# A change to a kernel

A Trainium2 kernel in raw Bass. Each change is traced through the code before it is run; then its result is given, and at the end why.

## The inputs

The reference program's inputs, by name, type and shape:

~~~text
x: float32 [64, 128, 384]
adj: float32 [64, 128, 128]
L0_gnn_W_left: float32 [2, 384, 384]
L0_gnn_W_right: float32 [2, 384, 384]
L0_gnn_W_lin: float32 [2, 384, 384]
L0_gnn_b_lin: float32 [2, 384]
L0_gnn_ln_a: float32 [2, 384]
L0_gnn_ln_b: float32 [2, 384]
L1_gnn_Wl: float32 [2, 384, 384]
L1_gnn_bl: float32 [2, 384]
L1_gnn_Ws: float32 [2, 384, 384]
L1_gnn_bs: float32 [2, 384]
L1_gnn_Wr: float32 [2, 384, 384]
L1_gnn_br: float32 [2, 384]
L1_gnn_ln_w: float32 [2, 384]
L1_gnn_ln_b: float32 [2, 384]
L2_gnn_Wq: float32 [384, 384]
L2_gnn_Wk: float32 [384, 384]
L2_gnn_Wv: float32 [384, 384]
L2_gnn_bv: float32 [384]
L2_gnn_Wo: float32 [384, 384]
L2_gnn_bo: float32 [384]
L3_gnn_W_left: float32 [384, 384]
L3_gnn_b_left: float32 [384]
L3_gnn_W_self: float32 [384, 384]
L3_gnn_b_self: float32 [384]
L3_gnn_W_right: float32 [384, 384]
L3_gnn_b_right: float32 [384]
L3_gnn_gamma: float32 [384]
L3_gnn_beta: float32 [384]
~~~

## The kernel

This version passes the check below. Parts that the changes do not touch are left out, as marked.

~~~python
from contextlib import ExitStack
import concourse.bass as bass
from concourse import mybir
F32 = mybir.dt.float32
F32R = mybir.dt.float32r
ALU = mybir.AluOpType
ACT = mybir.ActivationFunctionType
AX_X = mybir.AxisListType.X
B, S, H = 64, 128, 384
P = 128
KC = H // P
GB = 2
NIT = B // (2 * GB)
HE = H + 2
BN = 6
# ... lines 16 to 22 left out
    def sb(self, name, shape, dt=F32):
        return self.ctx.enter_context(self.nc.sbuf_tensor(self.prefix + name, [P] + shape, dt))
    def ps(self, name, shape):
        return self.ctx.enter_context(self.nc.psum_tensor(self.prefix + name, [P] + shape, F32))
    def sem(self, name):
        self.sems.append(self.nc.alloc_semaphore(self.prefix + name))
        return self.sems[-1]
class Shared:
    SLOTS = 6
    def __init__(self, nc, ctx):
        sb = lambda name, shape: ctx.enter_context(nc.sbuf_tensor(name, [P] + shape, F32))
# ... lines 34 to 40 left out
        self.xin = [sb(f"xin{p}", [GB, H]) for p in range(2)]
        self.adjin = [sb(f"adjin{p}", [GB, S]) for p in range(2)]
        self.o = [sb(f"o{p}", [GB, H]) for p in range(2)]
        self.x_loaded = [nc.alloc_semaphore(f"x_loaded{p}") for p in range(2)]
        self.adj_loaded = [nc.alloc_semaphore(f"adj_loaded{p}") for p in range(2)]
        self.stored = [nc.alloc_semaphore(f"stored{p}") for p in range(2)]
# ... lines 47 to 73 left out
def first(it):
    return isinstance(it, int) and it == 0
# ... lines 76 to 87 left out
def split_product(pe, out, his, los, rhis, rlos, first=True, close=True, late=None):
# ... lines 89 to 99 left out
def after(eng, sem, count):
    if not isinstance(count, int) or count > 0:
        eng.wait_ge(sem, count)
def gat_phase(nc, x_in, adj, b_lin, ln_a, ln_b, ln_a_cols, ln_b_cols, shared, weights, next_weights, next_adj, x_out, adj_t_out):
# ... lines 104 to 106 left out
    with ExitStack() as ctx:
# ... lines 108 to 120 left out
        xin, adjin, o = shared.xin, shared.adjin, shared.o
        x_loaded, adj_loaded, stored = shared.x_loaded, shared.adj_loaded, shared.stored
        base = shared.enter()
        xres = [m.sb(f"xres{p}", [GB, H]) for p in range(2)]
        adj_t = [m.sb(f"adj_t{p}", [GB, S]) for p in range(2)]
        masks = [m.sb(f"masks{p}", [GB, 2, S]) for p in range(2)]
        h_f = m.sb("h_f", [KC, GB, S])
        h_hi = [m.sb(f"h_hi{p}", [KC, GB, S], F32R) for p in range(2)]
        h_lo = [m.sb(f"h_lo{p}", [KC, GB, S], F32R) for p in range(2)]
# ... lines 130 to 153 left out
        ystats = m.sb("ystats", [GB, BN])
        ymv = [m.sb(f"ymv{p}", [GB, 2]) for p in range(2)]
        yv = m.sb("yv", [GB])
        yr = [m.sb(f"yr{p}", [GB]) for p in range(2)]
# ... lines 158 to 161 left out
        c_loaded = m.sem("c_loaded")
# ... lines 163 to 167 left out
        xin_free = [m.sem(f"xin_free{p}") for p in range(2)]
        tp_ready = m.sem("tp_ready")
        f_ready = m.sem("f_ready")
        hh_ready = m.sem("hh_ready")
        h_ready = m.sem("h_ready")
# ... lines 173 to 181 left out
        a_ready = m.sem("a_ready")
# ... lines 183 to 199 left out
        yst_ready = m.sem("yst_ready")
        ymv_ready = m.sem("ymv_ready")
        yv_ready = m.sem("yv_ready")
        yr_ready = m.sem("yr_ready")
        o_ready = m.sem("o_ready")
# ... lines 205 to 211 left out
        def next_of(it, k):
            return (it, (k + 1) // 2, (k + 1) % 2) if k < n - 1 else (it + 1, 0, 0)
# ... lines 214 to 265 left out
        def _(pool):
            pool.wait_ge(c_loaded, 16 * 6)
            def open_visit(it, l, p, v):
                if l == 0:
                    pool.wait_ge(adjt_ready, 2 * it + p + 1)
                    pool.sem_inc(pool_gate, 1)
                    pool.affine_select(out=masks[p][:, :, 0, :], in_=adj_t[p][:], compare_op=ALU.is_ge, fill=0.0,
                                       base=0, pattern=[[0, GB], [-1, S]], channel_multiplier=1)
                    pool.affine_select(out=masks[p][:, :, 1, :], in_=adjin[p][:], compare_op=ALU.is_gt, fill=0.0,
                                       base=0, pattern=[[0, GB], [1, S]], channel_multiplier=-1).then_inc(mask_ready, 1)
# ... lines 276 to 291 left out
            def half(it, k, has_prev, has_next):
                v = n * it + k
                pi, pl, pp = prev_of(it, k)
                ni, nl, np_ = next_of(it, k)
# ... lines 296 to 314 left out
        def _(act):
# ... lines 316 to 319 left out
            def open_visit(it, l, p, v):
                act.wait_ge(tp_ready, v + 1)
                if l == 0:
                    act.wait_ge(adjt_stored[p], 16 * it + 16)
                    act.activation(adj_t[p][:], tp[:, :, H:512], ACT.Copy).then_inc(adjt_ready, 1)
                    for b in range(GB):
                        i = act.activation(h_f[:, :, b, :], tp[:, b, 0:H].rearrange("p (c s) -> p c s", c=KC), ACT.Copy)
                else:
                    for c in range(KC):
                        i = act.activation(h_f[:, c], tp[:, :, c * P:(c + 1) * P], ACT.Relu,
                                           bias=b_cols[:, c:c + 1], scale=a_cols[:, c:c + 1])
                i.then_inc(f_ready, 1)
# ... lines 332 to 342 left out
            def keep_x(it, p, v):
                act.wait_ge(x_loaded[p], base + 16 * it + 16)
                act.wait_ge(tp_ready, v + 1)
                after(act, y_ready, 2 * it + p - 1)
                act.activation(xres[p][:], xin[p][:], ACT.Copy).then_inc(xin_free[p], 1)
# ... lines 348 to 352 left out
            def half(it, k, has_prev, has_next):
                v = n * it + k
                pi, pl, pp = prev_of(it, k)
                ni, nl, np_ = next_of(it, k)
# ... lines 357 to 378 left out
        def _(dve):
# ... lines 380 to 429 left out
            def out_stats(it, p):
                g = 2 * it + p
                dve.wait_ge(y_ready, g + 1)
                for b in range(GB):
                    dve.bn_stats(ystats[:, b], y[p][:, b]).then_inc(yst_ready, 1)
            def out_variance(it, p):
                g = 2 * it + p
                dve.wait_ge(yst_ready, GB * (g + 1))
                dve.sem_inc(dve_gate, 1)
                for b in range(GB):
                    dve.bn_aggr(ymv[p][:, b], ystats[:, b]).then_inc(ymv_ready, 1)
                dve.wait_ge(ymv_ready, GB * (g + 1))
                dve.tensor_scalar(yv[:].unsqueeze(2), ymv[p][:, :, 1:2], 1e-5, None, ALU.add).then_inc(yv_ready, 1)
            def output(it, p):
                g = 2 * it + p
                dve.wait_ge(yr_ready, g + 1)
                dve.wait_ge(stored[p], base + 16 * it + 16)
                for b in range(GB):
                    i = dve.tensor_scalar(o[p][:, b], y[p][:, b], ymv[p][:, b, 0:1], yr[p][:, b:b + 1],
                                          ALU.subtract, ALU.mult)
                i.then_inc(o_ready, 1)
            def half(it, k, has_prev, has_next):
                v = n * it + k
                pi, pl, pp = prev_of(it, k)
                ni, nl, np_ = next_of(it, k)
# ... lines 455 to 519 left out
        def _(pe):
            def open_visit(it, l, p, v):
                after(pe, f_ready, v)
                if l == 0:
                    pe.wait_ge(x_loaded[p], base + 16 * it + 16)
                    pe.wait_ge(adj_loaded[p], base + 16 * it + 16)
                    src = xin[p]
                else:
                    pe.wait_ge(tn_ready, v - 1)
                    src = tn
                for b in range(GB):
                    for c in range(KC):
                        i = pe.transpose(tp[:, b, c * P:(c + 1) * P], src[:, b, c * P:(c + 1) * P], ident[:])
                    if l == 0:
                        i = pe.transpose(tp[:, b, H:512], adjin[p][:, b], ident[:])
                i.then_inc(tp_ready, 1)
# ... lines 536 to 577 left out
            def half(it, k, has_prev, has_next):
                v = n * it + k
                l, p = k // 2, k % 2
                ni, nl, np_ = next_of(it, k)
# ... lines 582 to 592 left out
def digcn_phase(nc, x_in, adj_t, b_up, b_self, b_low, ln_g, ln_b, ln_g_cols, ln_b_cols, shared, next_weights, next_adj, x_out):
# ... lines 594 to 597 left out
    with ExitStack() as ctx:
# ... lines 599 to 608 left out
        xin, adjin, o = shared.xin, shared.adjin, shared.o
        x_loaded, adj_loaded, stored = shared.x_loaded, shared.adj_loaded, shared.stored
        base = shared.enter()
        xres = [m.sb(f"xres{p}", [GB, H]) for p in range(2)]
        adj_d = [m.sb(f"adj_d{p}", [GB]) for p in range(2)]
        masks = [m.sb(f"masks{p}", [GB, 2, S]) for p in range(2)]
        h_f = m.sb("h_f", [KC, GB, S])
        h_hi = [m.sb(f"h_hi{p}", [KC, GB, S], F32R) for p in range(2)]
        h_lo = [m.sb(f"h_lo{p}", [KC, GB, S], F32R) for p in range(2)]
# ... lines 618 to 624 left out
        mx = m.sb("mx", [GB])
        nb = m.sb("nb", [GB])
# ... lines 627 to 648 left out
        ystats = m.sb("ystats", [GB, BN])
        ymv = m.sb("ymv", [GB, 2])
        yv = m.sb("yv", [GB])
        yr = [m.sb(f"yr{p}", [GB]) for p in range(2)]
        ynm = [m.sb(f"ynm{p}", [GB]) for p in range(2)]
# ... lines 654 to 657 left out
        c_loaded = m.sem("c_loaded")
# ... lines 659 to 663 left out
        xin_free = [m.sem(f"xin_free{p}") for p in range(2)]
        tp_ready = m.sem("tp_ready")
        f_ready = m.sem("f_ready")
        hh_ready = m.sem("hh_ready")
        h_ready = m.sem("h_ready")
# ... lines 669 to 675 left out
        mx_ready = m.sem("mx_ready")
        nb_ready = m.sem("nb_ready")
# ... lines 678 to 684 left out
        a_ready = m.sem("a_ready")
# ... lines 686 to 701 left out
        yst_ready = m.sem("yst_ready")
        ymv_ready = m.sem("ymv_ready")
        yv_ready = m.sem("yv_ready")
        yr_ready = m.sem("yr_ready")
        ynm_ready = m.sem("ynm_ready")
        o_ready = m.sem("o_ready")
# ... lines 708 to 715 left out
        def next_of(it, k):
            return (it, (k + 1) // 2, (k + 1) % 2) if k < n - 1 else (it + 1, 0, 0)
# ... lines 718 to 761 left out
        def _(pool):
            def open_visit(it, l, p, v):
                if l == 0:
                    pool.wait_ge(adj_loaded[p], base + 16 * it + 16)
                    after(pool, au_ready, v - 1)
                    pool.sem_inc(pool_gate, 1)
                    pool.affine_select(out=masks[p][:, :, 0, :], in_=adjin[p][:], compare_op=ALU.is_gt, fill=0.0,
                                       base=0, pattern=[[0, GB], [-1, S]], channel_multiplier=1)
                    pool.affine_select(out=masks[p][:, :, 1, :], in_=adjin[p][:], compare_op=ALU.is_gt, fill=0.0,
                                       base=0, pattern=[[0, GB], [1, S]], channel_multiplier=-1).then_inc(mask_ready, 1)
# ... lines 772 to 803 left out
            def half(it, k, has_prev, has_next):
                v = n * it + k
                pi, pl, pp = prev_of(it, k)
                ni, nl, np_ = next_of(it, k)
# ... lines 808 to 827 left out
        def _(act):
# ... lines 829 to 832 left out
            def open_visit(l, v):
                act.wait_ge(tp_ready, v + 1)
                if l == 0:
                    for b in range(GB):
                        i = act.activation(h_f[:, :, b, :], tp[:, b, 0:H].rearrange("p (c s) -> p c s", c=KC), ACT.Copy)
                else:
                    for c in range(KC):
                        i = act.activation(h_f[:, c], tp[:, :, c * P:(c + 1) * P], ACT.Relu,
                                           bias=b_cols[:, c:c + 1], scale=g_cols[:, c:c + 1])
                i.then_inc(f_ready, 1)
# ... lines 843 to 854 left out
            def take_self(b, p, v):
                act.wait_ge(pj_ready, JOBS * v + LO_JOBS + b + 1)
                act.activation(vself[:, b], pj[:, (LO_JOBS + b) % RING, 0:H], ACT.Copy,
                               scale=dself[p][:, b:b + 1]).then_inc(self_taken, 1)
            def exps(it, l, p, v):
# ... lines 860 to 862 left out
                if l:
                    act.wait_ge(nb_ready, ML * 2 * it + 2 * (l - 1) + p + 1)
                for b in range(GB):
                    act.activation(e_s[:, b], us[:, 0, b], ACT.Exp, scale=1.0 / TEMPER,
                                   bias=nb[:, b:b + 1] if l else 0.0,
                                   accum_out=esum[p][:, b:b + 1]).then_inc(e_ready, 1)
            def take_transposed(it, l, p):
                c = ML * 2 * it + 2 * (l - 1) + p
                act.wait_ge(et_ready, c + 1)
                act.activation(e_t[:], us[:, 1], ACT.Copy).then_inc(et_taken, 1)
            def take_attention(v):
                act.wait_ge(au_ready, v + 1)
                act.activation(a_hi[:], au[:], ACT.Copy).then_inc(ah_ready, 1)
# ... lines 876 to 881 left out
            def keep_x(it, p, v):
                act.wait_ge(tp_ready, v + 1)
                after(act, y_ready, 2 * it + p - 1)
                act.activation(xres[p][:], xin[p][:], ACT.Copy).then_inc(xin_free[p], 1)
            def output(it, p):
                act.wait_ge(ynm_ready, 2 * it + p + 1)
                act.wait_ge(stored[p], base + 16 * it + 16)
                for b in range(GB):
                    i = act.activation(o[p][:, b], y[p][:, b], ACT.Identity, scale=yr[p][:, b:b + 1], bias=ynm[p][:, b:b + 1])
                i.then_inc(o_ready, 1)
            def half(it, k, has_prev, has_next):
                v = n * it + k
                pi, pl, pp = prev_of(it, k)
                ni, nl, np_ = next_of(it, k)
# ... lines 896 to 937 left out
            act.wait_ge(c_loaded, 16 * CONSTS)
            halves(act, L, half, last)
        @block.vector
        def _(dve):
            dve.memset(v_hi[:, :, :, H:HE].bitcast(F32), 1.0).then_inc(dconst, 1)
            dve.memset(v_lo[:, :, :, H:HE].bitcast(F32), 0.0).then_inc(dconst, 1)
            def split_weights(l):
                for w in range(3 * l, 3 * l + 3):
                    dve.wait_ge(w_hi_done, w + 1)
                    dve.tensor_tensor(w_lo[:, w], raw[:, w], w_hi[:, w].bitcast(F32), ALU.subtract).then_inc(w_ready, 1)
# ... lines 948 to 953 left out
            def open_visit(p, v):
                dve.wait_ge(hh_ready, v + 1)
                dve.tensor_tensor(h_lo[p][:], h_f[:], h_hi[p][:].bitcast(F32), ALU.subtract).then_inc(h_ready, 1)
            def row_max(it, l, p, v):
                c = ML * 2 * it + 2 * (l - 1) + p
                dve.wait_ge(us_ready, v + 1)
                dve.tensor_reduce(mx[:], us[:, 0], AX_X, ALU.max).then_inc(mx_ready, 1)
                dve.wait_ge(mx_ready, c + 1)
                dve.tensor_scalar(nb[:], mx[:], -1.0 / TEMPER, None, ALU.mult).then_inc(nb_ready, 1)
            def diagonal(it, p, v):
# ... lines 964 to 969 left out
                dve.tensor_tensor(dself[p][:], diag[:], adj_d[p][:], ALU.mult).then_inc(d_ready, 1)
            def take_f32(j, l, v):
                dve.wait_ge(pj_ready, JOBS * v + j + 1)
                dve.tensor_tensor(v_f[:, j // 2, j % 2], pj[:, j % RING, 0:H], v_bias[:, 3 * l + j % 2],
                                  ALU.add).then_inc(f32_taken, 1)
            def take_lo(j, v):
                dve.wait_ge(hi_ready, LO_JOBS * v + j + 1)
                dve.tensor_tensor(v_lo[:, j // 2, j % 2, 0:H], v_f[:, j // 2, j % 2],
                                  v_hi[:, j // 2, j % 2, 0:H].bitcast(F32), ALU.subtract).then_inc(lo_ready, 1)
            def take_attention(v):
                dve.wait_ge(ah_ready, v + 1)
                dve.tensor_tensor(a_lo[:], au[:], a_hi[:].bitcast(F32), ALU.subtract).then_inc(a_ready, 1)
            def close_sums(p, v):
                dve.wait_ge(cx_ready, v + 1)
                dve.scalar_tensor_tensor(part[:].unsqueeze(2), esum[p][:].unsqueeze(2), 1e-10, cx[:, :, H:H + 1],
                                         ALU.mult, ALU.add).then_inc(part_ready, 1)
                after(dve, tn_ready, v)
                for b in range(GB):
                    dve.wait_ge(own_ready, GB * v + b + 1)
                    dve.tensor_tensor(cn[:, b], cx[:, b, 0:H], own[:, b], ALU.add).then_inc(cn_ready, 1)
                dve.wait_ge(part_ready, v + 1)
                dve.tensor_tensor(den[:], part[:], dself[p][:], ALU.add).then_inc(den_ready, 1)
                dve.wait_ge(den_ready, v + 1)
                dve.scalar_tensor_tensor(dd[:], den[:], 1e-12, den[:], ALU.mult, ALU.mult).then_inc(dd_ready, 1)
            def close_stats(v):
                for b in range(GB):
                    dve.wait_ge(cn_ready, GB * v + b + 1)
                    dve.bn_stats(stats[:, b], cn[:, b]).then_inc(st_ready, 1)
            def close_variance(v):
                dve.wait_ge(st_ready, GB * (v + 1))
                dve.sem_inc(dve_gate, 1)
                for b in range(GB):
                    dve.bn_aggr(mv[:, b], stats[:, b]).then_inc(mv_ready, 1)
                dve.wait_ge(mv_ready, GB * (v + 1))
                dve.wait_ge(dd_ready, v + 1)
                dve.tensor_tensor(vs[:].unsqueeze(2), mv[:, :, 1:2], dd[:].unsqueeze(2), ALU.add).then_inc(vs_ready, 1)
            def shift(v):
                dve.wait_ge(rr_ready, v + 1)
                dve.scalar_tensor_tensor(nm[:].unsqueeze(2), mv[:, :, 0:1], -1.0, rr[:].unsqueeze(2), ALU.mult,
                                         ALU.mult).then_inc(nm_ready, 1)
            def residual(it, p):
                g = 2 * it + p
                after(dve, o_ready, g - 1)
                dve.wait_ge(xin_free[p], it + 1)
                dve.wait_ge(t3_ready, g + 1)
                dve.scalar_tensor_tensor(y[p][:], t3[:], 0.0, xres[p][:], ALU.max, ALU.add).then_inc(y_ready, 1)
            def out_stats(it, p):
                dve.wait_ge(y_ready, 2 * it + p + 1)
                for b in range(GB):
                    dve.bn_stats(ystats[:, b], y[p][:, b]).then_inc(yst_ready, 1)
            def out_variance(it, p):
                g = 2 * it + p
                dve.wait_ge(yst_ready, GB * (g + 1))
                dve.sem_inc(dve_gate, 1)
                for b in range(GB):
                    dve.bn_aggr(ymv[:, b], ystats[:, b]).then_inc(ymv_ready, 1)
                dve.wait_ge(ymv_ready, GB * (g + 1))
                dve.tensor_scalar(yv[:].unsqueeze(2), ymv[:, :, 1:2], 1e-5, None, ALU.add).then_inc(yv_ready, 1)
            def out_shift(it, p):
                g = 2 * it + p
                dve.wait_ge(yr_ready, g + 1)
                dve.scalar_tensor_tensor(ynm[p][:].unsqueeze(2), ymv[:, :, 0:1], -1.0, yr[p][:].unsqueeze(2), ALU.mult,
                                         ALU.mult).then_inc(ynm_ready, 1)
            def half(it, k, has_prev, has_next):
                v = n * it + k
                l, p = k // 2, k % 2
                pi, pl, pp = prev_of(it, k)
                ni, nl, np_ = next_of(it, k)
# ... lines 1038 to 1071 left out
            def last():
# ... lines 1073 to 1082 left out
                dve.tensor_tensor(t2[:], tn[:], g_row[:].unsqueeze(1).broadcast_to([P, GB, H]), ALU.mult).then_inc(t2_ready, 1)
                dve.wait_ge(t2_ready, g + 1)
                dve.tensor_tensor(t3[:], t2[:], b_row[:].unsqueeze(1).broadcast_to([P, GB, H]), ALU.add).then_inc(t3_ready, 1)
                residual(NIT - 1, 1)
                out_stats(NIT - 1, 1)
                out_variance(NIT - 1, 1)
                out_shift(NIT - 1, 1)
            adjacency_diagonal(0, 0, 0)
            open_visit(0, 0)
            split_weights(0)
            dve.wait_ge(c_loaded, 16 * CONSTS)
            halves(dve, L, half, last)
        @block.tensor
        def _(pe):
            def open_visit(it, l, p, v):
                if l == 0:
                    pe.wait_ge(x_loaded[p], base + 16 * it + 16)
                    src = xin[p]
                else:
                    pe.wait_ge(tn_ready, v - 1)
                    src = tn
                for b in range(GB):
                    for c in range(KC):
                        i = pe.transpose(tp[:, b, c * P:(c + 1) * P], src[:, b, c * P:(c + 1) * P], ident[:])
                i.then_inc(tp_ready, 1)
            def scores(v):
                pe.wait_ge(f_ready, v + 1)
                after(pe, e_ready, GB * v)
                for b in range(GB):
                    for c in range(KC):
                        i = pe.matmul(us[:, 0, b], h_f[:, c, b], h_f[:, c, b], start=(c == 0), stop=(c == KC - 1))
                i.then_inc(us_ready, 1)
            def transpose_exps(it, l, p, v):
                pe.wait_ge(e_ready, GB * (v + 1))
                after(pe, et_taken, ML * 2 * it + 2 * (l - 1) + p)
# ... lines 1118 to 1120 left out
            def project(j, it, l, p, v):
                if j == 0:
                    pe.wait_ge(h_ready, v + 1)
                if j in (1, 2):
                    after(pe, self_taken, GB * (v - 1) + j)
                else:
                    after(pe, f32_taken, LO_JOBS * v + (j - RING + 1 if j else 0))
                b, s = (j // 2, j % 2) if j < LO_JOBS else (j - LO_JOBS, 2)
                if first(it):
                    pe.wait_ge(w_ready, 3 * l + s + 1)
                w = 3 * l + s
                split_product(
                    pe, pj[:, j % RING, 0:H], [h_hi[p][:, c, b] for c in range(KC)], [h_lo[p][:, c, b] for c in range(KC)],
                    [w_hi[:, w, c] for c in range(KC)], [w_lo[:, w, c] for c in range(KC)]).then_inc(pj_ready, 1)
            def attend(v):
                after(pe, cn_ready, GB * v)
                pe.wait_ge(a_ready, v + 1)
                if first(v):
# ... lines 1139 to 1144 left out
            def half(it, k, has_prev, has_next):
                v = n * it + k
                l, p = k // 2, k % 2
                ni, nl, np_ = next_of(it, k)
# ... lines 1149 to 1155 left out
                if has_next:
                    open_visit(ni, nl, np_, v + 1)
                for j in range(4, JOBS):
                    project(j, it, l, p, v)
                attend(v)
            open_visit(0, 0, 0, 0)
            halves(pe, L, half, lambda: None)
def mha_phase(nc, x_in, adj, b_v, b_o, shared, next_weights, next_adj, x_out):
    n = 2
    HEADS = 12
    D = H // HEADS
    R = P // D
    SCALE = float(H) ** -0.5
    HJ = HEADS // 3
    with ExitStack() as ctx:
        m = Memory(nc, ctx, "mh_")
        raw, ident, mhalf_c = shared.raw, shared.ident, shared.mhalf_c
        w_count = list(shared.loads)
        w_hi = m.sb("w_hi", [4, KC, H], F32R)
        w_lo = m.sb("w_lo", [4, KC, H], F32R)
        bv_row = m.sb("bv_row", [H])
        bo_row = m.sb("bo_row", [H])
        xin, adjin, o = shared.xin, shared.adjin, shared.o
# ... lines 1179 to 1208 stand in the diff
        c_loaded = m.sem("c_loaded")
        w_hi_done = m.sem("w_hi_done")
        w_ready = m.sem("w_ready")
# ... lines 1212 to 1218 stand in the diff
        qk_taken = m.sem("qk_taken")
        v_done = m.sem("v_done")
# ... lines 1221 to 1232 stand in the diff
        p_ready = m.sem("p_ready")
        et_done = m.sem("et_done")
        et_taken = m.sem("et_taken")
        av_done = m.sem("av_done")
        oh_ready = m.sem("oh_ready")
        av_taken = m.sem("av_taken")
        wo_done = m.sem("wo_done")
        wo_taken = m.sem("wo_taken")
        yst_ready = m.sem("yst_ready")
# ... lines 1242 to 1247 stand in the diff
            return ra[:, (job + k) % 2, :]
        def e_bank(i):
            return rb[:, (i if i < 3 else i + 1) % 2, :]
        def v_bank():
            return rb[:, 1, :]
        def prev_of(it, k):
            return (it, 0) if k else (it - 1, 1)
        def next_of(it, k):
            return (it, 1) if k == 0 else (it + 1, 0)
        @block.sync
        def _(sp):
            def load_x(it, p, x=x_in, at=None):
                after(sp, xin_free[p], it)
                at = (2 * it + p) * GB if at is None else at
                sp.dma_start(xin[p][:], x[bass.ds(at, GB)].rearrange("b s h -> s b h")).then_inc(x_loaded[p], 16)
            def load_adj(it, p, a=adj, at=None):
                after(sp, a_ready, GB * R * (2 * it + p - 1))
                at = (2 * it + p) * GB if at is None else at
                sp.dma_start(adjin[p][:], a[bass.ds(at, GB)].rearrange("b s t -> s b t")).then_inc(adj_loaded[p], 16)
            def store(it, p):
                sp.wait_ge(o_ready, 2 * it + p + 1)
                g = (2 * it + p) * GB
                sp.dma_start(x_out[bass.ds(g, GB)].rearrange("b s h -> s b h"), o[p][:]).then_inc(stored[p], 16)
            sp.dma_start(bv_row[:], b_v.partition_broadcast(P)).then_inc(c_loaded, 16)
            sp.dma_start(bo_row[:], b_o.partition_broadcast(P)).then_inc(c_loaded, 16)
# ... lines 1273 to 1275 left out
            sp.wait_ge(w_ready, 4)
            shared.load(sp, next_weights)
            with sp.Fori(1, NIT - 1) as it:
                for p in range(2):
                    load_x(it + 1, p)
                    store(it - 1, p)
                    load_adj(it + 1, p)
            for p in range(2):
                sp.wait_ge(stored[p], base + 32)
                load_x(NIT, p, x_out, GB * p)
                store(NIT - 2, p)
                load_adj(NIT, p, next_adj, GB * p)
            for p in range(2):
                store(NIT - 1, p)
        @block.gpsimd
        def _(pool):
            def normalise(b, v):
                pool.wait_ge(rd_ready, GB * v + b + 1)
                for i in range(3):
# ... lines 1295 to 1317 stand in the diff
            def split_weights(*slots):
                for w in slots:
                    act.wait_ge(shared.loaded[w], 16 * w_count[w])
# ... lines 1321 to 1329 stand in the diff
                               ACT.Copy).then_inc(qk_taken, 1)
            def take_e(b, parts, v):
                for i in parts:
                    act.wait_ge(et_done, 3 * (GB * v + b) + i + 1)
                    act.activation(at[:, HJ * i:HJ * (i + 1)], e_bank(3 * b + i).rearrange("p (h s) -> p h s", h=HJ),
                                   ACT.Copy).then_inc(et_taken, 1)
            def take_o(b, k, v):
                act.wait_ge(av_done, GB * v + b + 1)
                act.activation(o_hi[:], a_bank(3 + 3 * b, k)[:, 0:H].rearrange("p (c s) -> p c s", c=KC),
                               ACT.Copy).then_inc(oh_ready, 1)
            def exps(part, b, v):
                if part == 0:
                    act.wait_ge(nb_ready, GB * v + b + 1)
# ... lines 1343 to 1350 stand in the diff
                    take_e(0, (0, 1), v - 1)
                    exps(0, 1, v - 1)
                take_qk(2, k, v)
                if has_prev:
                    take_e(0, (2,), v - 1)
                    exps(1, 1, v - 1)
                    exps(2, 1, v - 1)
                    take_o(0, k, v - 1)
# ... lines 1359 to 1364 stand in the diff
                if has_next:
                    open_visit(1, v + 1, k)
                exps(1, 0, v)
                exps(2, 0, v)
            def last():
                v = n * NIT - 1
                exps(0, 1, v)
# ... lines 1372 to 1396 stand in the diff
            def scale_scores(it, b, p, v):
                dve.wait_ge(adj_loaded[p], base + 16 * it + 16)
                dve.wait_ge(sc_ready, GB * v + b + 1)
                for r in range(R):
                    dve.scalar_tensor_tensor(a_s[b][:, KC * r:KC * (r + 1)], sc[:, r, 0:KC * S].rearrange("p (c s) -> p c s", c=KC),
                                             SCALE, adjin[p][:, b].unsqueeze(1).broadcast_to([P, KC, S]),
# ... lines 1403 to 1427 stand in the diff
                                  o_hi[:].bitcast(F32), ALU.subtract).then_inc(av_taken, 1)
            def add_x(it, b, p, k, v):
# ... lines 1430 to 1477 stand in the diff
                    add_x(pi, 1, pp, k, v - 1)
# ... lines 1479 to 1508 stand in the diff
            def open_visit(it, b, p, v, k):
                if b == 0:
                    pe.wait_ge(x_loaded[p], base + 16 * it + 16)
# ... lines 1512 to 1518 stand in the diff
            def project_qk(c, k, v):
                if first(v):
                    pe.wait_ge(w_ready, 2)
                if c == 0:
                    pe.wait_ge(h_ready, GB * (v + 1))
                elif c == 1:
                    after(pe, wo_taken, GB * (v - 1))
                else:
                    pe.wait_ge(qk_taken, KC * v + 1)
                for w in range(2):
                    i = split_product(
                        pe, a_bank(c, k)[:, w * GB * S:(w + 1) * GB * S],
                        [w_hi[:, w, i, c * P:(c + 1) * P] for i in range(KC)],
                        [w_lo[:, w, i, c * P:(c + 1) * P] for i in range(KC)],
                        [h_hi[:, i].rearrange("p b s -> p (b s)") for i in range(KC)],
                        [h_lo[:, i].rearrange("p b s -> p (b s)") for i in range(KC)])
                i.then_inc(qk_done, 1)
            def project_v(b, v, has_prev):
                if has_prev:
                    pe.wait_ge(et_taken, 6 * (v - 1) + 3 * b + 2)
                else:
                    after(pe, v_taken, GB * v + b)
                if first(v):
                    pe.wait_ge(w_ready, 3)
                split_product(pe, v_bank()[:, 0:H], [h_hi[:, c, b] for c in range(KC)], [h_lo[:, c, b] for c in range(KC)],
                              [w_hi[:, 2, c] for c in range(KC)], [w_lo[:, 2, c] for c in range(KC)]).then_inc(v_done, 1)
            def scores(b, v):
                pe.wait_ge(qk_taken, KC * (v + 1))
                after(pe, a_ready, R * (GB * v + b))
                for c in range(KC):
                    for r in range(R):
# ... lines 1550 to 1552 left out
            def transpose_attention(b, parts, v, projects):
                for i in parts:
                    pe.wait_ge(p_ready, 3 * (GB * v + b) + i + 1)
                    if (b, i) == (0, 0):
                        after(pe, et_taken, 6 * v)
# ... lines 1558 to 1563 left out
                    for h in range(HJ):
                        t = pe.transpose(e_bank(3 * b + i)[:, h * S:(h + 1) * S], a_s[b][:, HJ * i + h], ident[:])
                    t.then_inc(et_done, 1)
            def attend(b, p, k, v, projects):
                pe.wait_ge(et_taken, 6 * v + 3 * b + 3)
                if b == 0:
                    if projects:
                        pe.wait_ge(qk_taken, KC * (v + 1) + 2)
                    else:
                        after(pe, wo_taken, GB * v)
                        after(pe, av_taken, GB * v)
                else:
                    pe.wait_ge(wo_taken, GB * v + 1)
                out = a_bank(3 + 3 * b, k)
                for c in range(KC):
                    for r in range(R):
                        h = R * c + r
# ... lines 1581 to 1583 left out
            def project_out(b, k, v, projects):
                pe.wait_ge(av_taken, GB * v + b + 1)
                if first(v):
# ... lines 1587 to 1589 left out
                split_product(pe, a_bank(4 + 4 * b, k)[:, 0:H], [o_hi[:, c] for c in range(KC)], [o_lo[:, c] for c in range(KC)],
                              [w_hi[:, 3, c] for c in range(KC)], [w_lo[:, 3, c] for c in range(KC)]).then_inc(wo_done, 1)
            def half(it, k, has_prev, has_next):
                v = n * it + k
                pi, pp = prev_of(it, k)
                ni, np_ = next_of(it, k)
# ... lines 1596 to 1603 left out
                if has_prev:
                    attend(0, pp, k, v - 1, True)
# ... lines 1606 to 1609 left out
                if has_next:
                    open_visit(ni, 0, np_, v + 1, k)
# ... lines 1612 to 1614 left out
                if has_prev:
                    attend(1, pp, k, v - 1, True)
# ... lines 1617 to 1675 left out
~~~

## The check

Each version is built for the chip and then run in the instruction-level simulator with its race detector on. The run must end, and the outputs must be finite and agree with the reference within bounds. A version can fail by a data race, a semaphore race, a deadlock, NaN or inf, wrong values, a read of memory that it has not written, or a refusal by the build. The simulator fills memory that was never written with NaN and refuses most reads of bytes that still belong to an earlier tile.

## Change 1, to the kernel above

~~~diff
--- before.py
+++ after.py
@@ -1179,30 +1179,28 @@
         x_loaded, adj_loaded, stored = shared.x_loaded, shared.adj_loaded, shared.stored
         base = shared.enter()
         xres = [m.sb(f"xres{p}", [GB, H]) for p in range(2)]
-        h_f = m.sb("h_f", [KC, GB, S])
         h_hi = m.sb("h_hi", [KC, GB, S], F32R)
         h_lo = m.sb("h_lo", [KC, GB, S], F32R)
         qk = m.sb("qk", [KC, 2, GB, S])
         v_s = [m.sb(f"v_s{p}", [GB, H]) for p in range(2)]
         a_s = [m.sb(f"a_s{b}", [HEADS, S]) for b in range(GB)]
         e_s = [m.sb(f"e_s{b}", [HEADS, S]) for b in range(GB)]
-        mx = [m.sb(f"mx{b}", [HEADS]) for b in range(GB)]
+        nb = [m.sb(f"nb{b}", [HEADS]) for b in range(GB)]
+        a_half = [m.sb(f"a_half{b}", [HEADS, S // 2]) for b in range(GB)]
         mn = [m.sb(f"mn{b}", [HEADS]) for b in range(GB)]
-        nb = [m.sb(f"nb{b}", [HEADS]) for b in range(GB)]
-        zero = [m.sb(f"zero{b}", [HEADS]) for b in range(GB)]
-        pad = [m.sb(f"pad{b}", [HEADS]) for b in range(GB)]
-        keep = [m.sb(f"keep{b}", [HEADS]) for b in range(GB)]
+        low = [m.sb(f"low{b}", [HEADS]) for b in range(GB)]
         esum = [m.sb(f"esum{b}", [HEADS]) for b in range(GB)]
         rec = m.sb("rec", [HEADS])
         rd = [m.sb(f"rd{b}", [HEADS]) for b in range(GB)]
         at = m.sb("at", [HEADS, S])
         o_hi = m.sb("o_hi", [KC, S], F32R)
         o_lo = m.sb("o_lo", [KC, S], F32R)
-        y = m.sb("y", [GB, H])
+        y = [m.sb(f"y{k}", [GB, H]) for k in range(n)]
         ystats = m.sb("ystats", [GB, BN])
-        ymv = m.sb("ymv", [GB, 2])
+        ymv = [m.sb(f"ymv{k}", [GB, 2]) for k in range(n)]
         yv = m.sb("yv", [GB])
         yr = m.sb("yr", [GB])
+        ynm = m.sb("ynm", [GB])
         ra = m.ps("ra", [2, 512])
         rb = m.ps("rb", [2, 512])
         sc = m.ps("sc", [R, 512])
@@ -1212,7 +1210,6 @@
         dve_gate = m.sem("dve_gate")
         xin_free = [m.sem(f"xin_free{p}") for p in range(2)]
         tp_ready = m.sem("tp_ready")
-        f_ready = m.sem("f_ready")
         hh_ready = m.sem("hh_ready")
         h_ready = m.sem("h_ready")
         qk_done = m.sem("qk_done")
@@ -1221,12 +1218,10 @@
         v_taken = m.sem("v_taken")
         sc_ready = m.sem("sc_ready")
         a_ready = m.sem("a_ready")
-        mx_ready = m.sem("mx_ready")
         nb_ready = m.sem("nb_ready")
+        half_ready = m.sem("half_ready")
         mn_ready = m.sem("mn_ready")
-        zero_ready = m.sem("zero_ready")
-        pad_ready = m.sem("pad_ready")
-        keep_ready = m.sem("keep_ready")
+        low_ready = m.sem("low_ready")
         e_ready = m.sem("e_ready")
         rec_ready = m.sem("rec_ready")
         rd_ready = m.sem("rd_ready")
@@ -1242,6 +1237,7 @@
         ymv_ready = m.sem("ymv_ready")
         yv_ready = m.sem("yv_ready")
         yr_ready = m.sem("yr_ready")
+        ynm_ready = m.sem("ynm_ready")
         o_ready = m.sem("o_ready")
         block = ctx.enter_context(nc.Block())
         def a_bank(job, k):
@@ -1295,23 +1291,42 @@
                     heads = slice(HJ * i, HJ * (i + 1))
                     pool.tensor_tensor(a_s[b][:, heads], e_s[b][:, heads],
                                        rd[b][:, heads].unsqueeze(2).broadcast_to([P, HJ, S]), ALU.mult).then_inc(p_ready, 1)
+            def halve(b, v):
+                pool.wait_ge(a_ready, R * (GB * v + b + 1))
+                pool.tensor_tensor(a_half[b][:], a_s[b][:, :, 0:S // 2], a_s[b][:, :, S // 2:S],
+                                   ALU.add).then_inc(half_ready, 1)
+            def keep_x(it, p, v):
+                pool.wait_ge(x_loaded[p], base + 16 * it + 16)
+                pool.wait_ge(tp_ready, GB * (v + 1))
+                after(pool, wo_taken, GB * (v - 1))
+                pool.tensor_tensor(xres[p][:], xin[p][:], bo_row[:].unsqueeze(1).broadcast_to([P, GB, H]),
+                                   ALU.add).then_inc(xin_free[p], 1)
             def out_norm(v):
                 pool.wait_ge(yv_ready, v + 1)
+                after(pool, ynm_ready, v)
                 pool.tensor_tensor(yr[:], yv[:], mhalf_c[:], ALU.pow).then_inc(yr_ready, 1)
             def half(it, k, has_prev, has_next):
                 v = n * it + k
+                ni, np_ = next_of(it, k)
                 if has_prev:
                     normalise(0, v - 1)
                 if not first(it):
                     out_norm(v - 2)
                 if has_prev:
+                    halve(1, v - 1)
                     normalise(1, v - 1)
+                halve(0, v)
+                if has_next:
+                    keep_x(ni, np_, v + 1)
             def last():
                 v = n * NIT - 1
                 normalise(0, v)
                 out_norm(v - 1)
+                halve(1, v)
                 normalise(1, v)
                 out_norm(v)
+            pool.wait_ge(c_loaded, 16 * 2)
+            keep_x(0, 0, 0)
             halves(pool, 1, half, last)
         @block.scalar
         def _(act):
@@ -1321,9 +1336,9 @@
                     act.activation(w_hi[:, w], raw[:, w], ACT.Copy).then_inc(w_hi_done, 1)
             def open_visit(b, v, k):
                 act.wait_ge(tp_ready, GB * v + b + 1)
-                after(act, h_ready, GB * (v - 1) + b + 1)
-                act.activation(h_f[:, :, b, :], a_bank(5 + 2 * b, k)[:, 0:H].rearrange("p (c s) -> p c s", c=KC),
-                               ACT.Copy).then_inc(f_ready, 1)
+                after(act, v_done, GB * v)
+                act.activation(h_hi[:, :, b, :], a_bank(5 + 2 * b, k)[:, 0:H].rearrange("p (c s) -> p c s", c=KC),
+                               ACT.Copy).then_inc(hh_ready, 1)
             def take_qk(c, k, v):
                 act.wait_ge(qk_done, KC * v + c + 1)
                 act.activation(qk[:, c], a_bank(c, k).rearrange("p (w b s) -> p w b s", w=2, b=GB),
@@ -1343,8 +1358,20 @@
                 for h in range(HJ * part, HJ * (part + 1)):
                     act.activation(e_s[b][:, h], a_s[b][:, h], ACT.Exp, bias=nb[b][:, h:h + 1],
                                    accum_out=esum[b][:, h:h + 1]).then_inc(e_ready, 1)
+            def out_variance(k, v):
+                act.wait_ge(ymv_ready, GB * (v + 1))
+                after(act, yr_ready, v)
+                act.activation(yv[:].unsqueeze(2), ymv[k][:, :, 1:2], ACT.Copy, bias=1e-5).then_inc(yv_ready, 1)
+            def output(it, p):
+                act.wait_ge(ynm_ready, 2 * it + p + 1)
+                act.wait_ge(stored[p], base + 16 * it + 16)
+                for b in range(GB):
+                    i = act.activation(o[p][:, b], y[p][:, b], ACT.Identity, scale=yr[:, b:b + 1], bias=ynm[:, b:b + 1])
+                i.then_inc(o_ready, 1)
             def half(it, k, has_prev, has_next):
                 v = n * it + k
+                if not first(it):
+                    out_variance(k, v - 2)
                 take_qk(0, k, v)
                 take_qk(1, k, v)
                 if has_prev:
@@ -1359,6 +1386,8 @@
                     take_e(1, (0, 1, 2), v - 1)
                 if has_next:
                     open_visit(0, v + 1, k)
+                if not first(it):
+                    output(it - 1, k)
                 exps(0, 0, v)
                 if has_prev:
                     take_o(1, k, v - 1)
@@ -1372,25 +1401,23 @@
                 take_e(0, (0, 1, 2), v)
                 exps(1, 1, v)
                 exps(2, 1, v)
+                out_variance(0, v - 1)
                 take_o(0, 0, v)
                 take_e(1, (0, 1, 2), v)
+                output(NIT - 1, 0)
                 take_o(1, 0, v)
+                out_variance(1, v)
+                output(NIT - 1, 1)
             for b in range(GB):
                 open_visit(b, 0, -1)
             split_weights(0, 1, 2, 3)
             halves(act, 1, half, last)
         @block.vector
         def _(dve):
-            def open_visit(b, v):
-                dve.wait_ge(f_ready, GB * v + b + 1)
-                dve.tensor_copy(h_hi[:, :, b], h_f[:, :, b]).then_inc(hh_ready, 1)
+            def open_visit(b, v, k):
                 dve.wait_ge(hh_ready, GB * v + b + 1)
-                dve.tensor_tensor(h_lo[:, :, b], h_f[:, :, b], h_hi[:, :, b].bitcast(F32), ALU.subtract).then_inc(h_ready, 1)
-            def keep_x(it, p, v):
-                dve.wait_ge(x_loaded[p], base + 16 * it + 16)
-                dve.wait_ge(tp_ready, GB * (v + 1))
-                dve.tensor_tensor(xres[p][:], xin[p][:], bo_row[:].unsqueeze(1).broadcast_to([P, GB, H]),
-                                  ALU.add).then_inc(xin_free[p], 1)
+                dve.tensor_tensor(h_lo[:, :, b], a_bank(5 + 2 * b, k)[:, 0:H].rearrange("p (c s) -> p c s", c=KC),
+                                  h_hi[:, :, b].bitcast(F32), ALU.subtract).then_inc(h_ready, 1)
             def take_v(b, p, v):
                 dve.wait_ge(v_done, GB * v + b + 1)
                 dve.tensor_tensor(v_s[p][:, b], v_bank()[:, 0:H], bv_row[:], ALU.add).then_inc(v_taken, 1)
@@ -1403,25 +1430,21 @@
                                              ALU.mult, ALU.add).then_inc(a_ready, 1)
             def find_max(b, v):
                 dve.wait_ge(a_ready, R * (GB * v + b + 1))
-                dve.tensor_reduce(mx[b][:], a_s[b][:], AX_X, ALU.max).then_inc(mx_ready, 1)
-                dve.wait_ge(mx_ready, GB * v + b + 1)
-                dve.tensor_scalar(nb[b][:], mx[b][:], -1.0, None, ALU.mult).then_inc(nb_ready, 1)
+                dve.tensor_reduce(nb[b][:], a_s[b][:], AX_X, ALU.max, negate=True).then_inc(nb_ready, 1)
             def find_pads(b, v):
                 u = GB * v + b
-                dve.tensor_reduce(mn[b][:], a_s[b][:], AX_X, ALU.min).then_inc(mn_ready, 1)
+                dve.wait_ge(half_ready, u + 1)
+                dve.tensor_reduce(mn[b][:], a_half[b][:], AX_X, ALU.min).then_inc(mn_ready, 1)
                 dve.wait_ge(mn_ready, u + 1)
-                dve.tensor_scalar(zero[b][:], mn[b][:], 0.0, None, ALU.is_equal).then_inc(zero_ready, 1)
-                dve.wait_ge(zero_ready, u + 1)
-                dve.scalar_tensor_tensor(pad[b][:], mx[b][:], 0.0, zero[b][:], ALU.is_equal, ALU.mult).then_inc(pad_ready, 1)
-                dve.wait_ge(pad_ready, u + 1)
-                dve.tensor_scalar(keep[b][:], pad[b][:], -1.0, 1.0, ALU.mult, ALU.add).then_inc(keep_ready, 1)
+                dve.wait_ge(nb_ready, u + 1)
+                dve.tensor_tensor(low[b][:], nb[b][:], mn[b][:], ALU.min).then_inc(low_ready, 1)
             def sums(b, v):
                 u = GB * v + b
                 dve.wait_ge(e_ready, HEADS * (u + 1))
                 dve.reciprocal(rec[:], esum[b][:]).then_inc(rec_ready, 1)
                 dve.wait_ge(rec_ready, u + 1)
-                dve.wait_ge(keep_ready, u + 1)
-                dve.tensor_tensor(rd[b][:], rec[:], keep[b][:], ALU.mult).then_inc(rd_ready, 1)
+                dve.wait_ge(low_ready, u + 1)
+                dve.scalar_tensor_tensor(rd[b][:], low[b][:], 0.0, rec[:], ALU.is_lt, ALU.mult).then_inc(rd_ready, 1)
             def take_o(b, k, v):
                 dve.wait_ge(oh_ready, GB * v + b + 1)
                 dve.tensor_tensor(o_lo[:], a_bank(3 + 3 * b, k)[:, 0:H].rearrange("p (c s) -> p c s", c=KC),
@@ -1430,48 +1453,46 @@
                 u = GB * v + b
                 dve.wait_ge(wo_done, u + 1)
                 dve.wait_ge(xin_free[p], it + 1)
-                dve.tensor_tensor(y[:, b], a_bank(4 + 4 * b, k)[:, 0:H], xres[p][:, b], ALU.add).then_inc(wo_taken, 1)
-            def out_stats(b, v):
+                after(dve, o_ready, 2 * it + p - 1)
+                dve.tensor_tensor(y[p][:, b], a_bank(4 + 4 * b, k)[:, 0:H], xres[p][:, b], ALU.add).then_inc(wo_taken, 1)
+            def out_stats(b, p, v):
                 u = GB * v + b
                 dve.wait_ge(wo_taken, u + 1)
-                dve.bn_stats(ystats[:, b], y[:, b]).then_inc(yst_ready, 1)
+                dve.bn_stats(ystats[:, b], y[p][:, b]).then_inc(yst_ready, 1)
                 dve.wait_ge(yst_ready, u + 1)
                 dve.sem_inc(dve_gate, 1)
-                dve.bn_aggr(ymv[:, b], ystats[:, b]).then_inc(ymv_ready, 1)
-            def variance(v):
-                dve.wait_ge(ymv_ready, GB * (v + 1))
-                dve.tensor_scalar(yv[:].unsqueeze(2), ymv[:, :, 1:2], 1e-5, None, ALU.add).then_inc(yv_ready, 1)
-            def output(it, p):
+                dve.bn_aggr(ymv[p][:, b], ystats[:, b]).then_inc(ymv_ready, 1)
+            def out_shift(it, p):
                 g = 2 * it + p
                 dve.wait_ge(yr_ready, g + 1)
-                dve.wait_ge(stored[p], base + 16 * it + 16)
-                for b in range(GB):
-                    i = dve.tensor_scalar(o[p][:, b], y[:, b], ymv[:, b, 0:1], yr[:, b:b + 1], ALU.subtract, ALU.mult)
-                i.then_inc(o_ready, 1)
+                after(dve, o_ready, g)
+                dve.scalar_tensor_tensor(ynm[:].unsqueeze(2), ymv[p][:, :, 0:1], -1.0, yr[:].unsqueeze(2), ALU.mult,
+                                         ALU.mult).then_inc(ynm_ready, 1)
             def half(it, k, has_prev, has_next):
                 v = n * it + k
                 pi, pp = prev_of(it, k)
                 ni, np_ = next_of(it, k)
                 if has_prev:
                     find_pads(1, v - 1)
+                take_v(0, k, v)
+                if has_prev:
+                    sums(1, v - 1)
                 if not first(it):
-                    output(it - 1, k)
-                take_v(0, k, v)
-                if has_prev:
-                    sums(1, v - 1)
+                    out_shift(it - 1, k)
+                if has_prev:
                     take_o(0, k, v - 1)
                 scale_scores(it, 0, k, v)
                 find_max(0, v)
                 if has_prev:
                     add_x(pi, 0, pp, k, v - 1)
-                    out_stats(0, v - 1)
+                    out_stats(0, pp, v - 1)
                 take_v(1, k, v)
                 if has_next:
-                    open_visit(0, v + 1)
+                    open_visit(0, v + 1, k)
                 if has_prev:
                     take_o(1, k, v - 1)
                 if has_next:
-                    open_visit(1, v + 1)
+                    open_visit(1, v + 1, k)
                 find_pads(0, v)
                 sums(0, v)
                 if has_prev:
@@ -1479,30 +1500,25 @@
                 scale_scores(it, 1, k, v)
                 find_max(1, v)
                 if has_prev:
-                    out_stats(1, v - 1)
-                    variance(v - 1)
-                if has_next:
-                    keep_x(ni, np_, v + 1)
+                    out_stats(1, pp, v - 1)
             def last():
                 v = n * NIT - 1
                 find_pads(1, v)
-                output(NIT - 1, 0)
                 sums(1, v)
+                out_shift(NIT - 1, 0)
                 take_o(0, 0, v)
                 add_x(NIT - 1, 0, 1, 0, v)
-                out_stats(0, v)
+                out_stats(0, 1, v)
                 take_o(1, 0, v)
                 add_x(NIT - 1, 1, 1, 0, v)
-                out_stats(1, v)
-                variance(v)
-                output(NIT - 1, 1)
+                out_stats(1, 1, v)
+                out_shift(NIT - 1, 1)
             for b in range(GB):
-                open_visit(b, 0)
+                open_visit(b, 0, -1)
             for w in range(4):
                 dve.wait_ge(w_hi_done, w + 1)
                 dve.tensor_tensor(w_lo[:, w], raw[:, w], w_hi[:, w].bitcast(F32), ALU.subtract).then_inc(w_ready, 1)
             dve.wait_ge(c_loaded, 16 * 2)
-            keep_x(0, 0, 0)
             halves(dve, 1, half, last)
         @block.tensor
         def _(pe):
@@ -1512,7 +1528,7 @@
                     after(pe, qk_taken, KC * v)
                     after(pe, av_taken, GB * (v - 2) + 1)
                 else:
-                    pe.wait_ge(f_ready, GB * v + 1)
+                    pe.wait_ge(h_ready, GB * v + 1)
                 for c in range(KC):
                     i = pe.transpose(a_bank(5 + 2 * b, k)[:, c * P:(c + 1) * P], xin[p][:, b, c * P:(c + 1) * P], ident[:])
                 i.then_inc(tp_ready, 1)
~~~

### Trace

1. The hunks in order; the diff touches only `mha_phase`.
- Buffers: `h_f`, `mx`, `zero`, `pad`, `keep` go. `a_half` [12,64] x2, `low`, `ynm` come. `y` and `ymv` become pairs. `nb` now receives a negated reduce.
- Semaphores: `f_ready`, `mx_ready`, `zero_ready`, `pad_ready`, `keep_ready` go. `half_ready`, `low_ready`, `ynm_ready` come.
- Pool: gains `halve` and `keep_x` (writes `xres`, increments `xin_free`); `out_norm` gains a wait on `ynm_ready`; a `c_loaded` wait comes first.
- ACT: `open_visit` writes `h_hi` straight from PSUM; gains `out_variance` and `output`.
- DVE: `open_visit` reads PSUM for `h_lo`; `find_max`, `find_pads`, `sums` rewritten; `add_x` gains an `o_ready` wait; `out_shift` replaces `output`.
- PE: the second transpose group waits on `h_ready` instead of `f_ready`.

2. Is the PSUM bank of the transposes free when reused, now that DVE reads it too? `a_bank(5,k)` and `a_bank(7,k)` are both `ra[:, (1+k)%2]`. For b=1, PE waits `h_ready >= GB*v+1`, the increment of the DVE read of b=0; that read waited for `hh_ready`, the ACT read. The next user of the bank is job 0 of the following half, and `project_qk` with c==0 waits `h_ready >= GB*(v+1)`. The prologue uses k=-1 on ACT and DVE alike: bank 4%2=0 and 6%2=0, and job 0 at k=0 is bank 0, behind the same wait. ACT and DVE read the bank one after the other through `hh_ready`, so there is no collision.

3. Is `h_hi` overwritten while still read? The old writer was DVE, after `take_v(1,k,v)`, which waits `v_done >= GB*v+2`. ACT's call for visit v+1 waits `v_done >= GB*(v+1)`, the same number. The DVE subtract of visit v had incremented `h_ready` before PE's `project_qk` of that visit. `h_lo` keeps its place behind `take_v(1)`.

4. Can that new ACT wait block for ever? `project_v(1,v)` needs `et_taken >= 6*(v-1)+5`. ACT executes `take_e(1,(0,1,2),v-1)` before `open_visit(0,v+1,k)`. In the first half the need is `v_taken >= 1`, from `take_v(0)`. The middle of PE's half is left out, so the exact place of `project_v(1)` relative to `open_visit(1)` is unseen. The old DVE order already needed `project_v(1)` before `project_out(1)`. With `open_visit(1)` now behind DVE's `open_visit(0)`, itself behind `take_v(1)`, one unseen order remains; it cannot count as a fault.

5. `keep_x` on Pool. `bo_row` is covered by `pool.wait_ge(c_loaded, 16 * 2)`, both loads. `xres[p]` of visit v+1 was last read by `add_x` of v-1; Pool waits `wo_taken >= GB*v`, exactly those two adds included. Visit 1: count 0, nothing to wait for. Visit 2, called in half 1: 2, the adds of visit 0. Readers wait `xin_free[p] >= it+1`. `xin` is released only after `tp_ready >= GB*(v+1)` and Pool's own read. DVE reaches `add_x(1,v-1)` after `sums(0,v)`, which needs `halve(0,v)`; Pool issues that before `keep_x`. No cycle there.

6. `halve`. It waits for all R increments of `a_ready` for its u, so `a_s[b]` is written. The counts on `half_ready` run halve(0,0), halve(1,0), halve(0,1): 1, 2, 3, matching `u + 1`. The overwritten `a_half[b]` was read by `find_pads(b,v-1)`, which DVE finished with a wait on `mn_ready` before `scale_scores(b,v)`. `normalise(b)` overwrites `a_s[b]` only after `rd_ready`, which follows `low_ready`, then `half_ready`. At half v, `halve(1,v-1)` sits behind `out_norm(v-2)`; that waits for ACT's `out_variance`, first in ACT's half, fed by `ymv_ready` of half v-1. DVE's `find_pads(1,v-1)` is not needed for it.

7. Is the pad test the same function? Old: the row is dropped when max and min are both 0. New: `low = min(-max, min(half sums))`, kept if below 0. All zero: 0 (either sign), not below 0, dropped. Max > 0: kept. Max = 0 with a negative entry: all entries are at most 0, so one sum is negative, kept. Max < 0: sums negative, kept. The reuse of `nb[b]` is safe: `sums(b,v-1)` waited for all 12 `e_ready` increments before `find_max(b,v)`. Low's own reads are waited by `mn_ready`, `nb_ready` and `low_ready`.

8. Output chain, half 2 (v=2): ACT `out_variance(0,0)` waits `ymv_ready >= 2`; Pool `out_norm(0)` waits `yv_ready >= 1`; DVE `out_shift(1-1,0)` waits `yr_ready >= 1`; ACT `output(0,0)` waits `ynm_ready >= 1`. In a middle half v the counts are 2(v-1), v-1, v-1, v-1. `output` gives y*r - mean*r, the old formula.

9. Overwrites in that chain. `yv`: ACT waits `yr_ready >= v`. `ynm`: DVE waits `o_ready >= g`. `y[p]`: `o_ready >= g-1`, so output g-2 is done. `ymv[p]` of g: the DVE `out_shift(g-2)` had waited `yr_ready`, hence ACT's read was over. Does `yr` have a hole, since ACT's `output(v-1)` reads it and Pool waits only `ynm_ready >= v`? Pool also waits `yv_ready >= v+1`, an increment by an ACT instruction issued after `output(v-1)`; the Trainium skill's tensor-engine page calls ScalarE's queue strict FIFO, and the update fires at completion. Thus the read is over when Pool writes.

10. Deadlock at the end, v=31. Pool: `normalise(0,31)`, `out_norm(30)`, `halve(1,31)`. DVE: `find_pads(1,31)` waits for that halve. ACT reaches `out_variance(0,30)` after the exps of b=1 and `take_e(0,...)`, which need `nb_ready` and `normalise(0)`, not DVE's pads; `ymv_ready` is already 62. Then `sums(1)`, `normalise(1)`, `take_e(1)`, `output(15,0)`. `add_x` needs `o_ready >= 30`, given in half 31. Last: `ymv_ready` 64, `yv_ready` 32, `ynm_ready` 32.

11. Sync: `output(it-1,k)` still waits `stored >= base+16*it`, the store of it-2. ACT's later place is fine: `load_x(it,1)` needs store(it-2,0), whose output belongs to ACT half 2it-2, before the transposes of half 2it.

12. Legality: Pool touches only SBUF in both new ops. The DVE subtract has one PSUM input. `ACT.Copy` takes an immediate bias 1e-5 within scale*in+bias; the Trainium skill gives adding a constant as work of this engine. `negate=True` on the reduce is taken as negating the result; the Trainium skill does not say. Space: -3072 for `h_f`, +6144, +3072, small ones: about 6 KB more, on printed buffers of roughly 150 KB against 208 KiB.

13. No fault stands. The riskiest new access is Pool's write of `yr` against ACT's `output` read, closed by `pool.wait_ge(yv_ready, v + 1)` with ACT's order. What remains is the unseen PE order and the builder's handling of the two new arguments. The forecast is a pass.

Verdict before the run: it passes the check (chance of passing: 82 in 100).

### Result

The version passed the check. It also gave the right result on a Trainium2 chip.

## Why change 1 passed

A near version deadlocked:

~~~text
DeadlockException: Deadlock detected!
simulate(): machine quiescent with 9 timeline(s) still parked — deadlock:
  Core 0: DVE waits for ACT, ACT waits for DVE.
  The program has branches, so an instruction said to be still to come may never run.
  Core 0: DVE is stuck at I-7205 (Reciprocal, kernel.py:1444): mh_e_ready (Sem132) is 40 and must be >= 48. ACT I-6722 (Activation, kernel.py:1359) adds 1 on each pass of its loop, and ACT is stuck in that loop at I-10804; 107 more instructions would add to it.
[cut]
~~~

From that version to this one:

~~~diff
--- before.py
+++ after.py
@@ -1379,6 +1379,4 @@
                     exps(0, 1, v - 1)
                 take_qk(2, k, v)
-                if not first(it):
-                    output(it - 1, k)
                 if has_prev:
                     take_e(0, (2,), v - 1)
@@ -1389,4 +1387,6 @@
                 if has_next:
                     open_visit(0, v + 1, k)
+                if not first(it):
+                    output(it - 1, k)
                 exps(0, 0, v)
                 if has_prev:
~~~

The place that could most easily break is ACT's new `output(it - 1, k)`. It waits on `ynm_ready`, which DVE's `out_shift` increments, and `out_shift` stands after `sums(1, v - 1)`. That call waits `e_ready >= HEADS*(u+1)`, so none of the twelve `Exp` activations of b=1 may stand behind `output` on ACT.

In the near version `output` came before `exps(1, 1, v - 1)` and `exps(2, 1, v - 1)`. The message fits half v=2: `u = 2*1 + 1 = 3`, and 12*4 = 48 is needed. Visit 0 gives 24, b=0 of visit 1 gives 12, and `exps(0, 1, v - 1)` gives 4, which makes 40. DVE is stuck at the `Reciprocal`. ACT's I-10804 is likely the wait of `output` on `ynm_ready`; the printed message does not say so.

In this version `output` follows both calls, `take_e(1, (0, 1, 2), v - 1)` and `open_visit(0, v + 1, k)`, so `e_ready` reaches 48 without `output`. The rest of the chain is fed earlier: `out_variance` opens ACT's half and releases Pool's `out_norm(v - 2)`. The deciding rule comes from the code and the message: an in-order engine must not wait for a result that needs its own later instructions.

The trace in hindsight. The forecast was right. Steps 8 and 10 come nearest to the deciding order. Step 8 has the right counts but never places `output` against `exps(1, 1, v - 1)` and `exps(2, 1, v - 1)`. Step 10 places the exps before the output chain only for `last()`. Step 13 names `yr` as riskiest instead.

Step 12 is false in "printed buffers of roughly 150 KB": those printed for `mha_phase` come to about 125 KB, and the shape of `raw` is left out.

Step 4 rested on left-out PE lines. Step 9 goes from a strict FIFO queue and an update that fires at completion to a finished read, which the queue statement alone does not give. The result settles the PE order, the legality of `negate=True` and of the `ACT.Copy` bias, and the space.

To carry over. When work moves to another in-order engine, list for each new wait the producer's earlier waits on its own engine, and check in the steady loop, not only the tail, that none needs instructions placed after the new wait.
